# A change to a kernel

A Trainium2 kernel in raw Bass. Each change is traced through the code before it is run; then its result is given, and at the end why.

## The inputs

From the reference program:

~~~python
kernel_name = 'mk_xattn_ffn_d2_seqx_r8_659a2a'
~~~

The reference program's inputs, by name, type and shape:

~~~text
x: float32 [16, 56, 256]
ctx_2048: float32 [16, 1500, 256]
L0_xattn_Wq: float32 [256, 256]
L0_xattn_bq: float32 [256]
L0_xattn_Wkv: float32 [256, 512]
L0_xattn_bkv: float32 [512]
L0_xattn_Wp: float32 [256, 256]
L0_xattn_bp: float32 [256]
L0_ffn_gate_w: float32 [256, 32]
L0_ffn_wg: float32 [32, 256, 96]
L0_ffn_wu: float32 [32, 256, 96]
L0_ffn_wd: float32 [32, 96, 256]
L0_ffn_sg: float32 [256, 192]
L0_ffn_su: float32 [256, 192]
L0_ffn_sd: float32 [192, 256]
L1_xattn_decay: float32 []
L1_xattn_W_in: float32 [256, 256]
L1_xattn_b_in: float32 [256]
L1_xattn_W_out: float32 [256, 256]
L1_xattn_b_out: float32 [256]
L1_xattn_gamma: float32 [256]
L1_xattn_beta: float32 [256]
L1_ffn_router_w: float32 [8, 256]
L1_ffn_w1: float32 [8, 352, 256]
L1_ffn_w2: float32 [8, 256, 176]
~~~

## The kernel

This version passes the check below. Parts that the changes do not touch are left out, as marked.

~~~python
import math
from contextlib import ExitStack
import concourse.bass as bass
from concourse import mybir
BATCH, SEQ, DIM = 16, 56, 256
TOK = BATCH * SEQ
LCTX = 1500
NKEY = BATCH * LCTX
HEADS, HDIM = 16, 16
P = 128
NC = DIM // P
TT = 2 * SEQ
NTT = TOK // TT
HALF = TOK // 2
TPH = HALF // TT
KT = 125
GEN = 4
NGEN = NKEY // (KT * GEN)
GK = KT * GEN
CT = 24
CK = CT * KT
NCH = NKEY // CK
# ... lines 23 to 26 left out
PARTS = 3
HROWS = PARTS * HDIM
QROWS = HDIM + HROWS
SROWS = 6
MROWS = SROWS + HROWS
ROWS1 = 64
QUAD = 32
# ... lines 34 to 39 left out
BANK = 512
ROUND = 12582912.0
HALFWORD = 8388608.0 + 25600.0
OFFSET = 1024.0
QMAX = 127.0
EPS = 1e-5
LOG255 = math.log(255.0)
TINY = 1e-8
def build(nc, t):
    f32, bf16, f16 = mybir.dt.float32, mybir.dt.bfloat16, mybir.dt.float16
    ALU, ACT, AX = mybir.AluOpType, mybir.ActivationFunctionType, mybir.AxisListType
    pe, act, dve, pool, sp = nc.tensor, nc.scalar, nc.vector, nc.gpsimd, nc.sync
    ctx = ExitStack()
    stages = [ctx]
    def semaphore(name):
        return stages[-1].enter_context(nc.semaphore(name))
    def stage(program):
        with ExitStack() as own:
            stages.append(own)
            program()
            nc.all_engine_barrier()
            stages.pop()
    def two(name):
        return [semaphore(f"{name}{u}") for u in range(2)]
    def sbuf(st, name, shape, dt=f32):
        return st.enter_context(nc.sbuf_tensor(name, shape, dt))
    def psum(st, name, shape, dt=f32):
        return st.enter_context(nc.psum_tensor(name, shape, dt))
# ... lines 68 to 70 left out
    def dve_done(ins):
        ins.then_inc(dve_wrote, 1)
        dve.wait_ge(dve_wrote, 1).then_inc(dve_wrote, -1)
    def pool_done(ins):
        ins.then_inc(pool_wrote, 1)
        pool.wait_ge(pool_wrote, 1).then_inc(pool_wrote, -1)
# ... lines 77 to 81 left out
    t_rows = scratch("t_rows", (SROWS, HEADS * NKEY // KT, KT), bf16)
    q_rows = scratch("q_rows", (NROWS, TOK), bf16)
    q_scale = scratch("q_scale", (TOK, HEADS), f32)
    v_raw = scratch("v_raw", (NKEY // KT, KT, DIM), f32)
    v_int = scratch("v_int", (HEADS, NCH, KT, CT * HDIM), f16)
    v_sum = scratch("v_sum", (NCH, HEADS * CT * HDIM // P, P), f32)
# ... lines 88 to 94 left out
    ident = sbuf(ctx, "ident", [P, P])
    ident_b = sbuf(ctx, "ident_b", [P, P], bf16)
    resid = sbuf(ctx, "resid", [TT, NTT, DIM])
    v_scale = sbuf(ctx, "v_scale", [KT, DIM])
# ... lines 99 to 104 stand in the diff
            pool_done(pool.memset(ident[:, :], 0.0))
            pool.affine_select(out=ident[:, :], in_=ident[:, :], compare_op=ALU.not_equal, fill=1.0, base=0,
                               pattern=[[-1, P]], channel_multiplier=1).then_inc(ident_ready, 1)
        def dve_program():
            dve.wait_ge(ident_ready, 1).then_inc(ident_ready, -1)
            dve.tensor_copy(ident_b[:, :], ident[:, :]).then_inc(ident_b_ready, 1)
            dve.wait_ge(x_landed, 16).then_inc(x_landed, -16)
        def pe_program():
            pe.wait_ge(ident_b_ready, 1).then_inc(ident_b_ready, -1)
        def sp_program():
            sp.dma_start(resid[:, :, :], token_tiles(t["x"])).then_inc(x_landed, 16)
# ... lines 116 to 120 left out
    class LayerNorm:
# ... lines 122 to 127 left out
        def on_dve(self):
# ... lines 129 to 134 left out
            dve.tensor_scalar(self.std[:, :], self.mv[:, :, 1], EPS, None, ALU.add).then_inc(self.var_ready, 1)
# ... lines 136 to 160 left out
    def queries():
        st = ExitStack()
# ... lines 163 to 168 left out
        amax = sbuf(st, "q_amax", [TT, NTT * HEADS])
# ... lines 170 to 176 left out
        h_ready, h_turned, hT_ready, q_ready = (
            semaphore(n) for n in ("hq_ready", "hq_turned", "hTq_ready", "q_ready"))
# ... lines 179 to 182 left out
        def sp_program():
            sp.dma_start(wq[:, :, :], halves_of(t["L0_xattn_Wq"])).then_inc(wq_landed, 16)
            sp.dma_start(bq[:, :], bcast(t["L0_xattn_bq"], TT)).then_inc(bq_landed, 16)
            sp.wait_ge(scale_ready, 1).then_inc(scale_ready, -1)
            sp.dma_start(token_tiles(q_scale), scale[:, :].rearrange("p (t h) -> p t h", h=HEADS))\
              .then_inc(q_stored, 16)
            sp.wait_ge(rows_ready, 1).then_inc(rows_ready, -1)
            sp.dma_start(q_rows.rearrange("(b r) n -> r b n", r=P), rows[:, :, :]).then_inc(q_stored, 16)
            sp.wait_ge(q_stored, 32).then_inc(q_stored, -32)
        def act_program():
            norm.on_act()
        def pe_program():
            pe.wait_ge(h_ready, 1).then_inc(h_ready, -1)
            transpose_tokens(h, ps).then_inc(h_turned, 1)
            pe.wait_ge(wq_landed, 16).then_inc(wq_landed, -16)
            pe.wait_ge(hT_ready, 1).then_inc(hT_ready, -1)
            project_tokens(hT, wq, psp).then_inc(q_ready, 1)
            pe.wait_ge(parts_ready, 1).then_inc(parts_ready, -1)
            flat = parts[:, :, :, :].rearrange("p t h r -> p t (h r)")
            for b in range(NPAIR):
                if b >= 4:
                    pe.wait_ge(pair_copied, 1).then_inc(pair_copied, -1)
                for i in range(NTT):
                    last = pe.transpose(psr[b % 4][:, i * TT:(i + 1) * TT], flat[:, i, b * P:(b + 1) * P],
                                        ident_b[0:TT, 0:TT])
                last.then_inc(pair_turned, 1)
            pe.wait_ge(pair_copied, 3).then_inc(pair_copied, -3)
        def dve_program():
# ... lines 211 to 217 left out
            flat = q[:, :, :].rearrange("p t n -> p (t n)")
# ... lines 219 to 231 left out
            def part(i):
# ... lines 233 to 263 left out
    def keys_and_values():
        st = ExitStack()
        wkv = sbuf(st, "wkv", [P, NC, 2 * DIM])
        bkv = sbuf(st, "bkv", [KT, 2 * DIM])
        cx = [sbuf(st, f"cx{u}", [P, NC, GK]) for u in range(2)]
        kv = [sbuf(st, f"kv{u}", [KT, GEN, 2 * DIM]) for u in range(2)]
# ... lines 270 to 276 stand in the diff
        v_top = sbuf(st, "v_top", [KT, DIM])
        v_amax = sbuf(st, "v_amax", [KT, DIM])
        v_all = sbuf(st, "v_all", [KT, DIM])
        psk = psum(st, "ps_kv", [KT, GEN, BANK])
        pst = psum(st, "ps_krows", [P, NBLK, GEN, P], bf16)
# ... lines 282 to 284 left out
        v_ready, v_out = semaphore("v_ready"), two("v_out")
        kr_ready, kq_ready, kq_free = semaphore("kr_ready"), semaphore("kq_ready"), semaphore("kq_free")
# ... lines 287 to 296 left out
        def part(i, u):
            return parts[u][:, :, DIM:].rearrange("p t (h r) -> p t h r", r=HROWS)[:, :, :, i * HDIM:(i + 1) * HDIM]
        def per_head(x):
            return x[:, :].rearrange("p (t h o) -> p t h o", t=GEN, o=1).to_broadcast([KT, GEN, HEADS, HDIM])
# ... lines 301 to 308 left out
        def sp_program():
            def load_ctx(n, u):
                sp.dma_start(cx[u][:, :, :], ctxT[:, :, bass.ds(n * GK, GK)]).then_inc(cx_ld[u], 16)
            def step(n, u, load, more, before):
                sp.wait_ge(v_ready, 1).then_inc(v_ready, -1)
                sp.dma_start(v_raw[bass.ds(n * GEN, GEN), :, :].rearrange("t p d -> p t d"),
                             kv[u][:, :, DIM:]).then_inc(v_out[u], 16)
                sp.wait_ge(cx_free[u], 1).then_inc(cx_free[u], -1)
                if load:
                    load_ctx(n + 2, u)
            sp.dma_start(wkv[:, :, :], halves_of(t["L0_xattn_Wkv"])).then_inc(wkv_landed, 16)
            sp.dma_start(bkv[:, :], bcast(t["L0_xattn_bkv"], KT)).then_inc(bkv_landed, 16)
            for u in range(2):
                sp.sem_inc(v_out[u], 16)
            load_ctx(0, 0)
            load_ctx(1, 1)
            over_steps(sp, step)
            for u in range(2):
                sp.wait_ge(v_out[u], 16).then_inc(v_out[u], -16)
        def pe_program():
# ... lines 329 to 353 left out
            pe.wait_ge(kv_bank_free, GEN).then_inc(kv_bank_free, -GEN)
            pe.wait_ge(rows_free, 1).then_inc(rows_free, -1)
        def dve_program():
            def step(n, u, load, more, before):
                dve.wait_ge(v_out[u], 16).then_inc(v_out[u], -16)
                for i in range(GEN):
                    dve.wait_ge(kv_ready, 1).then_inc(kv_ready, -1)
                    last = dve.tensor_tensor(kv[u][:, i, :], psk[:, i, :], bkv[:, :], ALU.add)
                    if i < GEN - 1:
                        last.then_inc(kv_bank_free, 1)
                dve_done(last)
                dve.sem_inc(kv_bank_free, 1)
# ... lines 366 to 381 stand in the diff
            dve.wait_ge(bkv_landed, 16).then_inc(bkv_landed, -16)
            dve_done(dve.memset(v_amax[:, :], 0.0))
            dve.sem_inc(kv_bank_free, GEN)
            over_steps(dve, step)
            dve.wait_ge(kq_free, 2).then_inc(kq_free, -2)
# ... lines 387 to 390 left out
            dve_done(dve.reciprocal(v_inv[:, :], v_scale[:, :]))
        def pool_program():
            def step(n, u, load, more, before):
                q4, r4 = by_head(kq[u]), by_head(rest[u])
# ... lines 395 to 400 stand in the diff
                pool.wait_ge(high_ready, 1).then_inc(high_ready, -1)
                pool.tensor_tensor(r4, q4, part(0, u), ALU.subtract).then_inc(rest_ready, 1)
                pool.wait_ge(mid_ready, 1).then_inc(mid_ready, -1)
                pool.tensor_tensor(part(2, u), r4, part(1, u), ALU.subtract).then_inc(low_ready, 1)
            pool.sem_inc(kq_free, 2)
# ... lines 406 to 409 left out
        def act_program():
# ... lines 411 to 421 left out
            def step(n, u, load, more, before):
                act.wait_ge(kq_ready, 1).then_inc(kq_ready, -1)
                act.activation(part(0, u), by_head(kq[u]), ACT.Copy).then_inc(high_ready, 1)
                act.wait_ge(rest_ready, 1).then_inc(rest_ready, -1)
                act.activation(part(1, u), by_head(rest[u]), ACT.Copy).then_inc(mid_ready, 1)
# ... lines 427 to 437 left out
        sp_program()
        pe_program()
        dve_program()
        pool_program()
# ... lines 442 to 567 stand in the diff
    UNITS = NQB * NPIECE
    def attention():
        st = ExitStack()
        k1 = [sbuf(st, f"k1_{u}", [ROWS1 + HROWS, CK], bf16) for u in range(2)]
        k2 = [sbuf(st, f"k2_{u}", [MROWS, CK + P - KT], bf16) for u in range(2)]
        q1 = [sbuf(st, f"q1_{u}", [ROWS1 + HROWS, TOK], bf16) for u in range(2)]
        q2 = [sbuf(st, f"q2_{u}", [MROWS, TOK], bf16) for u in range(2)]
# ... lines 575 to 582 stand in the diff
        unit_max = sbuf(st, "unit_max", [QB, NQB, NCH * NPIECE])
        run_max = sbuf(st, "run_max", [QB, NQB])
        shift = sbuf(st, "shift", [QB, NQB])
        shift_parts = sbuf(st, "shift_parts", [QB, NQB, SROWS], bf16)
# ... lines 587 to 592 stand in the diff
        weight = sbuf(st, "weight", [P, LCTX])
        wsum = sbuf(st, "wsum", [P, 1])
# ... lines 595 to 602 left out
        mean = sbuf(st, "mean_state", [P, NC, BATCH])
# ... lines 604 to 609 stand in the diff
        e_wrote = semaphore("e_wrote")
        s2_ready, s1_ready, s1_free, head_stored = (
            semaphore(n) for n in ("s2_ready", "s1_ready", "s1_free", "head_stored"))
        e_ready, e_free, r_ready, r_free = (semaphore(n) for n in ("e_ready", "e_free", "r_ready", "r_free"))
        ones_ready, decay_landed, decay_ready = (semaphore(n) for n in ("ones_ready", "decay_landed", "decay_ready"))
        shift_ready, shift_turned, q2_ready = (semaphore(n) for n in ("shift_ready", "shift_turned", "q2_ready"))
        sums_done, av_ready, av_turned, out_ready = (
            semaphore(n) for n in ("sums_done", "av_ready", "av_turned", "out_ready"))
        bias_landed, w_landed, sq_landed = semaphore("bias_landed"), semaphore("w_landed"), semaphore("sq_landed")
        b_in_ready, x_sum_ready, mean_ready, proj_ready = (
            semaphore(n) for n in ("b_in_ready", "x_sum_ready", "mean_ready", "proj_ready"))
# ... lines 621 to 644 left out
        def sp_program():
            def load_queries(h, y):
                sp.wait_ge(q1_free[y], 1).then_inc(q1_free[y], -1)
                for i in range(PARTS):
                    lo = ROWS1 + i * HDIM
                    sp.dma_start(q1[y][lo:lo + HDIM, :], q_rows[bass.ds(h * QROWS, HDIM), :]).then_inc(q1_ld[y], 16)
# ... lines 651 to 654 left out
            def load_first(h, j, u):
                sp.wait_ge(k1_free[u], 1).then_inc(k1_free[u], -1)
                sp.dma_start(k1[u][ROWS1:ROWS1 + HROWS, :],
                             k_rows[bass.ds(h * HROWS + DIM, HROWS), bass.ds(j * CK, CK)]).then_inc(k1_ld[u], 16)
            def load_second(h, j, u):
                sp.wait_ge(k2_free[u], 1).then_inc(k2_free[u], -1)
                for i in range(PARTS):
                    lo = SROWS + i * HDIM
                    sp.dma_start(k2[u][lo:lo + HDIM, 0:CK],
                                 k_rows[bass.ds(h * HDIM, HDIM), bass.ds(j * CK, CK)]).then_inc(k2_ld[u], 16)
# ... lines 665 to 669 left out
            def load_values(h, j, u):
# ... lines 671 to 674 left out
                blocks = CT * HDIM // P
                sp.dma_start(zt[u][ONES_ROW:ONES_ROW + 1, :, 0:HDIM],
                             v_sum[bass.ds(j, 1), bass.ds(h * blocks, blocks), :]
                             .rearrange("j b (t d) -> j (b t) d", d=HDIM)).then_inc(v_ld[u], 16)
# ... lines 679 to 688 stand in the diff
                    if h1 is not None and head_start:
                        load_queries(h1, y)
                        load_scaled_queries(h1, y)
# ... lines 692 to 698 stand in the diff
            for u in range(2):
# ... lines 700 to 710 left out
        def pe_program():
# ... lines 712 to 733 left out
            def sums(i, u, head_end=False):
# ... lines 735 to 743 left out
                last.then_inc(r_free, 2)
# ... lines 745 to 750 left out
                if head_end:
                    pe_done(last)
                    pe.sem_inc(e_free, 2)
                    pe.sem_inc(sums_done, 1)
                else:
                    last.then_inc(e_free, 2)
# ... lines 757 to 767 left out
            def shift_rows():
                pe.wait_ge(shift_ready, 1).then_inc(shift_ready, -1)
                for lo in (0, 4):
                    ps = turn.next()
                    pe.wait_ge(s1_free, 1).then_inc(s1_free, -1)
                    for b in range(lo, min(lo + 4, NQB)):
# ... lines 774 to 784 stand in the diff
                        pe.wait_ge(q2_ld[1 - y], 16).then_inc(q2_ld[1 - y], -16)
                        pe.wait_ge(q2_ready, 1).then_inc(q2_ready, -1)
                    if second:
                        pe.wait_ge(k2_ld[u], 64).then_inc(k2_ld[u], -64)
                    for i in range(CT):
# ... lines 790 to 802 left out
                                n += 1
# ... lines 804 to 809 stand in the diff
                            clear_sums()
                            if finished is not None:
                                turn_sums()
                        if first and last and i == CT - 2:
                            shift_rows()
                        if second and i % 2 and i > LAG:
                            sums(i - 1 - LAG, u)
# ... lines 817 to 824 stand in the diff
            for i in range(CT - LAG, CT, 2):
                sums(i, 1, head_end=(i == CT - 2))
# ... lines 827 to 841 left out
        def act_program():
            def scores(i, u, v_used):
                if i == 0:
                    act.wait_ge(sk_ld[u], 16).then_inc(sk_ld[u], -16)
                if i % 2 == 0:
                    act.wait_ge(e_free, 2).then_inc(e_free, -2)
# ... lines 848 to 852 left out
            def copy_sums():
                act.wait_ge(sums_done, 1).then_inc(sums_done, -1)
                act.activation(av[:, :], psav[:, 0:HALF], ACT.Copy).then_inc(av_ready, 1)
            def store_head(hd):
# ... lines 857 to 865 stand in the diff
                        if head_start and finished is not None:
                            if i == LAG:
# ... lines 868 to 874 stand in the diff
            copy_sums()
            store_head(HEADS - 1)
            act.wait_ge(head_stored, 16).then_inc(head_stored, -16)
            act.wait_ge(e_free, SLOTS).then_inc(e_free, -SLOTS)
            act.sem_inc(v_free[1], 1)
        def dve_program():
# ... lines 881 to 925 left out
            def weigh_context(b, u):
                dve.wait_ge(cb_ld[u], 16).then_inc(cb_ld[u], -16)
                for c in range(NC):
                    dve_done(dve.tensor_tensor_reduce(out=prod[:, :], in0=cb[u][:, c, :], in1=keep[:, :], scale=1.0,
                                                      scalar=0.0, op0=ALU.mult, op1=ALU.add,
# ... lines 931 to 940 stand in the diff
                            piece(n, u, j, y, last)
                            n += 1
                        if i == LAG + 1 and second and head_start and finished is not None:
                            head_result(turn.next())
                        if first and last and i == end - 1:
# ... lines 946 to 951 stand in the diff
                over_chunks(dve, chunk)
            for u in range(2):
# ... lines 954 to 956 left out
                dve.sem_inc(q1_free[u], 1)
# ... lines 958 to 973 stand in the diff
            dve.wait_ge(bias_landed, 32).then_inc(bias_landed, -32)
            dve.tensor_scalar(b_in[:, :], b_in[:, :], wsum[:, 0:1], None, ALU.mult).then_inc(b_in_ready, 1)
# ... lines 976 to 982 left out
        def pool_program():
            def rounded(i):
                pool.wait_ge(e_ready, 1).then_inc(e_ready, -1)
                if i % 2 == 0:
# ... lines 987 to 992 stand in the diff
                pool_done(pool.memset(zt[u][:, :, :], 0.0))
# ... lines 994 to 1002 stand in the diff
            pool.wait_ge(r_free, SLOTS).then_inc(r_free, -SLOTS)
        sp_program()
        pe_program()
        act_program()
# ... lines 1007 to 1010 left out
    def experts(st, tag, hT, comb, acc, n_exp, f, w_gu, w_dn):
# ... lines 1012 to 1020 left out
        gu_ready, up_free, gate_ready, hid_ready, dn_ready, dn_read = (
            semaphore(n + tag) for n in ("gu_ready", "up_free", "gate_ready", "hid_ready", "dn_ready", "dn_read"))
# ... lines 1023 to 1028 left out
        def sp_program():
            def load_gu(x, u):
                sp.dma_start(gu_w[u][:, :, :].rearrange("p c n -> p (c n)"),
                             w_gu[bass.ds(x, 1), :, :].rearrange("e p n -> (e p) n")).then_inc(gu_ld[u], 16)
# ... lines 1033 to 1049 left out
        def pe_program():
# ... lines 1051 to 1073 left out
        def act_program():
            def hidden():
                act.wait_ge(gu_ready, 1).then_inc(gu_ready, -1)
                act.activation(gate[:, :, :], psg[:, :, 0:HALF], ACT.Silu).then_inc(gate_ready, 1)
            hidden()
            over_experts(act, lambda x, u, left: hidden() if left != 1 else None)
        def dve_program():
# ... lines 1081 to 1123 left out
    def first_block():
        st, s2 = ExitStack(), ExitStack()
# ... lines 1126 to 1143 left out
        def sp_program():
            sp.dma_start(wp[:, :, :], halves_of(t["L0_xattn_Wp"])).then_inc(w_landed, 16)
            sp.dma_start(gw[:, :, :], halves_of(t["L0_ffn_gate_w"])).then_inc(w_landed, 16)
            sp.dma_start(bp[:, :], bcast(t["L0_xattn_bp"], TT)).then_inc(bp_landed, 16)
            sp.dma_start(h[:, :, :], token_tiles(attn_rows)).then_inc(attn_landed, 16)
        def pe_program():
            pe.wait_ge(a_ready, 1).then_inc(a_ready, -1)
            transpose_tokens(h, ps).then_inc(a_turned, 1)
            pe.wait_ge(w_landed, 32).then_inc(w_landed, -32)
            pe.wait_ge(aT_ready, 1).then_inc(aT_ready, -1)
            project_tokens(hT, wp, psp).then_inc(a_proj, 1)
            pe.wait_ge(h_ready, 1).then_inc(h_ready, -1)
            transpose_tokens(h, ps).then_inc(h_turned, 1)
            pe.wait_ge(hT_ready, 1).then_inc(hT_ready, -1)
            project_tokens(hT, gw, psp, N_EXP0).then_inc(gated, 1)
        def act_program():
            norm.on_act()
            act.wait_ge(pad_ready, 1).then_inc(pad_ready, -1)
            act.wait_ge(gated, 1).then_inc(gated, -1)
            act.activation(score[:, :, PAD0:], psp[:, :, 0:N_EXP0], ACT.Sigmoid).then_inc(score_ready, 1)
        def dve_program():
# ... lines 1165 to 1194 left out
    def second_block():
        st, s2 = ExitStack(), ExitStack()
# ... lines 1197 to 1214 left out
        rw_landed, gb_landed, sel_ready, summed = (
            semaphore(n) for n in ("rw_landed", "gb_landed", "sel_ready", "summed"))
        h_ready, h_turned, hT_ready, routed = (semaphore(n) for n in ("h1_ready", "h1_turned", "hT1_ready", "routed"))
        diff_ready, exp_ready = semaphore("diff_ready"), semaphore("exp_ready")
        def sp_program():
            sp.dma_start(rw[:, :, :], halves_of(t["router_wT"])).then_inc(rw_landed, 16)
            sp.dma_start(gamma[:, :], bcast(t["L1_xattn_gamma"], TT)).then_inc(gb_landed, 16)
            sp.dma_start(beta[:, :], bcast(t["L1_xattn_beta"], TT)).then_inc(gb_landed, 16)
# ... lines 1223 to 1228 left out
        def pe_program():
            pe.wait_ge(sel_ready, 1).then_inc(sel_ready, -1)
            for i in range(NTT):
                last = pe.matmul(psp[:, i, :], sel[:, i * TT:(i + 1) * TT], summary[:, :], start=True, stop=True)
            last.then_inc(summed, 1)
            pe.wait_ge(h_ready, 1).then_inc(h_ready, -1)
            transpose_tokens(h, ps).then_inc(h_turned, 1)
            pe.wait_ge(rw_landed, 16).then_inc(rw_landed, -16)
            pe.wait_ge(hT_ready, 1).then_inc(hT_ready, -1)
            project_tokens(hT, rw, psp, N_EXP1).then_inc(routed, 1)
        def act_program():
            norm_z.on_act()
            norm_y.on_act()
            norm_1.on_act()
            act.wait_ge(diff_ready, 1).then_inc(diff_ready, -1)
            act.activation(diff[:, :, :], diff[:, :, :], ACT.Exp).then_inc(exp_ready, 1)
        def dve_program():
# ... lines 1246 to 1289 left out
        both = np.concatenate([g, u], axis=2)
# ... lines 1291 to 1321 left out
~~~

## The check

Each version is built for the chip and then run in the instruction-level simulator with its race detector on. The run must end, and the outputs must be finite and agree with the reference within bounds. A version can fail by a data race, a semaphore race, a deadlock, NaN or inf, wrong values, a read of memory that it has not written, or a refusal by the build. The simulator fills memory that was never written with NaN and refuses most reads of bytes that still belong to an earlier tile.

## Change 1, to the kernel above

~~~diff
--- before.py
+++ after.py
@@ -99,6 +99,7 @@
     summary = sbuf(ctx, "summary", [BATCH, DIM])
     v_inv = sbuf(ctx, "v_inv", [KT, DIM])
     k_scale = sbuf(ctx, "k_scale", [KT, HEADS, NKEY // KT])
+    t_parts = sbuf(ctx, "t_parts", [KT, PARTS, HEADS, NKEY // KT], bf16)
     def constants():
         ident_ready, ident_b_ready, x_landed = semaphore("ident_ready"), semaphore("ident_b_ready"), semaphore("x_landed")
         def pool_program():
@@ -270,7 +271,8 @@
         kq = [sbuf(st, f"kq{u}", [KT, GEN, DIM]) for u in range(2)]
         rest = [sbuf(st, f"krest{u}", [KT, GEN, DIM]) for u in range(2)]
         scaled = [sbuf(st, f"k_scaled{u}", [KT, GEN * DIM]) for u in range(2)]
-        amax = sbuf(st, "k_amax", [KT, GEN * HEADS])
+        amax = [sbuf(st, f"k_amax{u}", [KT, GEN * HEADS]) for u in range(2)]
+        t_rest = sbuf(st, "t_rest", [KT, GEN * HEADS])
         scales = [sbuf(st, f"k_scale{u}", [KT, GEN * HEADS]) for u in range(2)]
         parts = [sbuf(st, f"kparts{u}", [KT, GEN, NROWS], bf16) for u in range(2)]
         rows = [sbuf(st, f"krows{u}", [P, NBLK, GK], bf16) for u in range(2)]
@@ -366,16 +368,16 @@
                 dve.sem_inc(cx_free[u], 1)
                 dve.sem_inc(v_ready, 1)
                 kg = kv[u][:, :, 0:DIM].rearrange("p t (h d) -> p t h d", d=HDIM)
-                dve.tensor_reduce(amax[:, :].rearrange("p (t h) -> p t h", t=GEN), kg, axis=AX.X,
+                dve.wait_ge(kq_free, 1).then_inc(kq_free, -1)
+                dve.tensor_reduce(amax[u][:, :].rearrange("p (t h) -> p t h", t=GEN), kg, axis=AX.X,
                                   op=ALU.max, apply_absolute_value=True)
                 dve_done(dve.tensor_reduce(v_top[:, :], kv[u][:, :, DIM:].rearrange("p t d -> p d t"), axis=AX.X,
                                            op=ALU.max, apply_absolute_value=True))
-                dve.wait_ge(kq_free, 1).then_inc(kq_free, -1)
-                dve.tensor_scalar(scales[u][:, :], amax[:, :], 1.0 / QMAX, TINY, ALU.mult, ALU.max)
+                dve.tensor_scalar(scales[u][:, :], amax[u][:, :], 1.0 / QMAX, TINY, ALU.mult, ALU.max)
                 dve_done(dve.tensor_tensor(v_amax[:, :], v_amax[:, :], v_top[:, :], ALU.max))
-                dve_done(dve.reciprocal(amax[:, :], scales[u][:, :]))
+                dve_done(dve.reciprocal(amax[u][:, :], scales[u][:, :]))
                 k4 = scaled[u][:, :].rearrange("p (t h d) -> p t h d", t=GEN, d=HDIM)
-                dve_done(dve.tensor_tensor(k4, kg, per_head(amax), ALU.mult))
+                dve_done(dve.tensor_tensor(k4, kg, per_head(amax[u]), ALU.mult))
                 dve.wait_ge(parts_free, 1).then_inc(parts_free, -1)
                 dve.tensor_scalar(parts[u][:, :, 0:DIM], scaled[u][:, :].rearrange("p (t n) -> p t n", t=GEN),
                                   ROUND, ROUND, ALU.add, ALU.subtract).then_inc(kr_ready, 1)
@@ -395,6 +397,13 @@
                 pool.wait_ge(kr_ready, 1).then_inc(kr_ready, -1)
                 pool.tensor_copy(k_scale[:, :, bass.ds(n * GEN, GEN)].rearrange("p h t -> p t h"),
                                  scales[u][:, :].rearrange("p (t h) -> p t h", t=GEN))
+                inv, left = (x[:, :].rearrange("p (t h) -> p t h", t=GEN) for x in (amax[u], t_rest))
+                high, mid, low = (t_parts[:, i, :, bass.ds(n * GEN, GEN)].rearrange("p h t -> p t h")
+                                  for i in range(PARTS))
+                pool_done(pool.tensor_copy(high, inv))
+                pool_done(pool.tensor_tensor(left, inv, high, ALU.subtract))
+                pool_done(pool.tensor_copy(mid, left))
+                pool.tensor_tensor(low, left, mid, ALU.subtract)
                 pool_done(pool.tensor_tensor(q4, ints(u), per_head(scales[u]), ALU.mult))
                 pool.sem_inc(kq_ready, 1)
                 pool.sem_inc(kq_free, 1)
@@ -442,126 +451,6 @@
         act_program()
         st.close()
     stage(keys_and_values)
-    def quantise_values():
-        st = ExitStack()
-        vf = [sbuf(st, f"vf{u}", [KT, CT, DIM]) for u in range(2)]
-        vq = [sbuf(st, f"vq{u}", [KT, HEADS, CT, HDIM], f16) for u in range(2)]
-        less = sbuf(st, "less", [KT, 1], f16)
-        NB = HEADS * CT * HDIM // P
-        sums = sbuf(st, "v_sums", [P, NB])
-        sums_t = sbuf(st, "v_sums_t", [NB, P])
-        NT = HEADS * NKEY // KT
-        NTB = NT // P
-        inv = sbuf(st, "k_inv", [KT, NT])
-        tparts = sbuf(st, "t_parts", [KT, PARTS, NT], bf16)
-        trows = sbuf(st, "t_rows_sb", [P, PARTS, NTB, KT], bf16)
-        ps_sum = psum(st, "ps_vsum", [P, BANK])
-        ps_sum_t = psum(st, "ps_vsum_t", [P, BANK])
-        ps_t = [psum(st, f"ps_trows{i}", [P, 8, P], bf16) for i in range(2)]
-        vf_ld, vf_free, vq_out = two("vf_ld"), two("vf_free"), two("vq_out")
-        vq_ready, less_ready = two("vq_ready"), semaphore("less_ready")
-        sums_ready, sums_copied, sums_turned, sums_out, sums_stored = (
-            semaphore(n) for n in ("vs_ready", "vs_copied", "vs_turned", "vs_out", "vs_stored"))
-        vq_summed = two("vq_summed")
-        t_ready, t_turned, t_copied, t_stored = (
-            semaphore(n) for n in ("t_ready", "t_turned", "t_copied", "t_stored"))
-        def sp_program():
-            with sp.Fori(0, NCH // 2) as i:
-                for u in range(2):
-                    sp.wait_ge(vf_free[u], 1).then_inc(vf_free[u], -1)
-                    sp.dma_start(vf[u][:, :, :], v_raw[bass.ds((i * 2 + u) * CT, CT), :, :]
-                                 .rearrange("t p d -> p t d")).then_inc(vf_ld[u], 16)
-            for u in range(2):
-                sp.wait_ge(vf_free[u], 1).then_inc(vf_free[u], -1)
-            sp.wait_ge(t_copied, NTB * PARTS // 8).then_inc(t_copied, -(NTB * PARTS // 8))
-            for r, part in enumerate((0, 0, 0, 1, 1, 2)):
-                sp.dma_start(t_rows[r].rearrange("(b q) k -> q b k", q=P), trows[:, part, :, :]).then_inc(t_stored, 16)
-            sp.wait_ge(t_stored, 16 * SROWS).then_inc(t_stored, -16 * SROWS)
-        def pe_program():
-            pe.wait_ge(t_ready, 1).then_inc(t_ready, -1)
-            for n in range(NTB * PARTS // 8):
-                if n >= 2:
-                    pe.wait_ge(t_copied, n - 1)
-                for i in range(8):
-                    part, b = divmod(n * 8 + i, NTB)
-                    last = pe.transpose(ps_t[n % 2][:, i, 0:KT], tparts[:, part, b * P:(b + 1) * P],
-                                        ident_b[0:KT, 0:KT])
-                last.then_inc(t_turned, 1)
-            pe.wait_ge(less_ready, 1).then_inc(less_ready, -1)
-            with pe.Fori(0, NCH // 2):
-                for u in range(2):
-                    pe.wait_ge(vq_ready[u], 1).then_inc(vq_ready[u], -1)
-                    flat = vq[u][:, :, :, :].rearrange("p h t d -> p (h t d)")
-                    for b in range(NB):
-                        last = pe.matmul(ps_sum[:, b:b + 1], flat[:, b * P:(b + 1) * P], less[:, :],
-                                         start=True, stop=True)
-                    last.then_inc(sums_ready, 1)
-                    pe.wait_ge(sums_copied, 1).then_inc(sums_copied, -1)
-                    pe.wait_ge(turned_free, 1).then_inc(turned_free, -1)
-                    pe.transpose(ps_sum_t[0:NB, 0:P], sums[:, :], ident[:, :]).then_inc(sums_turned, 1)
-            pe.wait_ge(turned_free, 1).then_inc(turned_free, -1)
-        def dve_program():
-            for u in range(2):
-                dve.sem_inc(vf_free[u], 1)
-                dve.sem_inc(vq_summed[u], 1)
-            flat = k_scale[:, :, :].rearrange("p h t -> p (h t)")
-            dve_done(dve.reciprocal(inv[:, :], flat))
-            dve_done(dve.tensor_copy(tparts[:, 0, :], inv[:, :]))
-            dve_done(dve.tensor_tensor(inv[:, :], inv[:, :], tparts[:, 0, :], ALU.subtract))
-            dve_done(dve.tensor_copy(tparts[:, 1, :], inv[:, :]))
-            dve.tensor_tensor(tparts[:, 2, :], inv[:, :], tparts[:, 1, :], ALU.subtract).then_inc(t_ready, 1)
-            dve.memset(less[:, :], -1.0).then_inc(less_ready, 1)
-            with dve.Fori(0, NCH // 2):
-                for u in range(2):
-                    dve.wait_ge(vf_ld[u], 16).then_inc(vf_ld[u], -16)
-                    dve_done(dve.tensor_tensor(vf[u][:, :, :], vf[u][:, :, :],
-                                               v_inv[:, :].rearrange("p (o d) -> p o d", o=1)
-                                               .to_broadcast([KT, CT, DIM]), ALU.mult))
-                    dve.wait_ge(vq_out[u], 16).then_inc(vq_out[u], -16)
-                    dve.wait_ge(vq_summed[u], 1).then_inc(vq_summed[u], -1)
-                    dve_done(dve.tensor_scalar(vq[u][:, :, :, :].rearrange("p h t d -> p t h d"),
-                                               vf[u][:, :, :].rearrange("p t (h d) -> p t h d", d=HDIM),
-                                               ROUND, ROUND, ALU.add, ALU.subtract))
-                    dve.sem_inc(vf_free[u], 1)
-                    dve.sem_inc(vq_out_ready, 1)
-                    dve.sem_inc(vq_ready[u], 1)
-                    dve.wait_ge(sums_ready, 1).then_inc(sums_ready, -1)
-                    dve.sem_inc(vq_summed[u], 1)
-                    dve.tensor_copy(sums[:, :], ps_sum[:, 0:NB]).then_inc(sums_copied, 1)
-            for u in range(2):
-                dve.wait_ge(vq_summed[u], 1).then_inc(vq_summed[u], -1)
-        def act_program():
-            for n in range(NTB * PARTS // 8):
-                act.wait_ge(t_turned, 1).then_inc(t_turned, -1)
-                part, b = divmod(n * 8, NTB)
-                act.activation(trows[:, part, b:b + 8, :], ps_t[n % 2][:, :, 0:KT], ACT.Copy).then_inc(t_copied, 1)
-            for u in range(2):
-                act.sem_inc(vq_out[u], 16)
-            act.sem_inc(sums_stored, 16)
-            act.sem_inc(turned_free, 1)
-            with act.Fori(0, NCH // 2) as i:
-                for u in range(2):
-                    act.wait_ge(vq_out_ready, 1).then_inc(vq_out_ready, -1)
-                    act.dma_start(v_int.rearrange("h j p n -> p h j n")[:, :, bass.ds(i * 2 + u, 1), :],
-                                  vq[u][:, :, :, :].rearrange("p h t d -> p h (t d)")
-                                  .rearrange("p h (o n) -> p h o n", o=1)).then_inc(vq_out[u], 16)
-                    act.wait_ge(sums_turned, 1).then_inc(sums_turned, -1)
-                    act.wait_ge(sums_stored, 16).then_inc(sums_stored, -16)
-                    act.activation(sums_t[:, :], ps_sum_t[0:NB, 0:P], ACT.Copy).then_inc(sums_out, 1)
-                    act.wait_ge(sums_out, 1).then_inc(sums_out, -1)
-                    act.sem_inc(turned_free, 1)
-                    act.dma_start(v_sum[bass.ds(i * 2 + u, 1), :, :].rearrange("o b n -> (o b) n"), sums_t[:, :])\
-                       .then_inc(sums_stored, 16)
-            for u in range(2):
-                act.wait_ge(vq_out[u], 16).then_inc(vq_out[u], -16)
-            act.wait_ge(sums_stored, 16).then_inc(sums_stored, -16)
-        vq_out_ready, turned_free = semaphore("vq_out_ready"), semaphore("vs_turned_free")
-        sp_program()
-        pe_program()
-        dve_program()
-        act_program()
-        st.close()
-    stage(quantise_values)
     SLOTS = 8
     LAG = 4
     START = 2
@@ -575,8 +464,9 @@
         sk = [sbuf(st, f"sk{u}", [KT, CT]) for u in range(2)]
         vt = [sbuf(st, f"vt{u}", [KT, CT, HDIM], f16) for u in range(2)]
         zt = [sbuf(st, f"zt{u}", [P, CT, WIDE]) for u in range(2)]
-        e = [sbuf(st, f"e{i}", [P, 2, HALF]) for i in range(SLOTS)]
-        r = [sbuf(st, f"r{i}", [KT, 2, HALF]) for i in range(SLOTS)]
+        er = sbuf(st, "er", [P, 2 * SLOTS, 2, HALF])
+        e = [er[:, i, :, :] for i in range(SLOTS)]
+        r = [er[0:KT, SLOTS + i, :, :] for i in range(SLOTS)]
         fold = sbuf(st, "fold", [P, 2 * QUAD])
         zeros = sbuf(st, "zeros", [KT, HALF], bf16)
         sq = sbuf(st, "sq", [QB, NQB, HEADS])
@@ -587,6 +477,17 @@
         av = sbuf(st, "av", [P, HALF])
         inv_z = sbuf(st, "inv_z", [TT, TPH, 2])
         head_out = sbuf(st, "head_out", [TT, NTT, HDIM])
+        s1st = ExitStack()
+        flat = er[0:KT, :, :, :].rearrange("p s g n -> p (s g n)")
+        vf = [flat[:, u * CT * DIM:(u + 1) * CT * DIM].rearrange("p (t d) -> p t d", d=DIM) for u in range(2)]
+        vq = [sbuf(s1st, f"vq{u}", [KT, HEADS, CT, HDIM], f16) for u in range(2)]
+        less = sbuf(s1st, "less", [KT, 1], f16)
+        VB = HEADS * CT * HDIM // P
+        sums_sb = sbuf(s1st, "v_sums", [P, VB])
+        sums_t = sbuf(s1st, "v_sums_t", [VB, P])
+        TB = HEADS * NKEY // KT // P
+        t_rows_sb = sbuf(s1st, "t_rows_sb", [P, PARTS, TB, KT], bf16)
+        s1st.close()
         decay = sbuf(st, "decay", [P, 1])
         keep = sbuf(st, "keep", [P, LCTX])
         ones_c = sbuf(st, "ones_c", [P, LCTX])
@@ -604,6 +505,15 @@
         ps1 = [psum(st, f"ps_sweep1_{i}", [P, BANK]) for i in range(3)]
         ps2 = [psum(st, f"ps_sweep2_{i}", [P, 2, BANK]) for i in range(2)]
         psav = psum(st, "ps_av", [P, BANK])
+        ps_t = [x[:, 0, :].bitcast(bf16).rearrange("p (i k) -> p i k", k=P) for x in ps2]
+        ps_sum, ps_sum_t = psav[:, 0:VB], psav[0:VB, P:2 * P]
+        vf_ld, vf_free, vq_out, vq_ready = (
+            two(n) for n in ("vf_ld", "vf_free", "vq_out", "vq_ready"))
+        vs_ready, vs_copied, vs_turned, vs_out, vs_stored, less_ready = (
+            semaphore(n) for n in ("vs_ready", "vs_copied", "vs_turned", "vs_out", "vs_stored", "less_ready"))
+        vr_ready, vr_wrote, v_all_stored = semaphore("vr_ready"), semaphore("vr_wrote"), semaphore("v_all_stored")
+        t_turned, t_copied, t_copied_in, t_stored = (
+            semaphore(n) for n in ("t_turned", "t_copied", "t_copied_in", "t_stored"))
         k1_ld, k1_free, k2_ld, k2_free, sk_ld, v_ld, v_free, q1_ld, q1_free, q2_ld, q2_free, cb_ld, cb_free = (
             two(n) for n in ("k1_ld", "k1_free", "k2_ld", "k2_free", "sk_ld", "v_ld", "v_free",
                              "q1_ld", "q1_free", "q2_ld", "q2_free", "cb_ld", "cb_free"))
@@ -679,10 +589,22 @@
             def load_context(b, u):
                 sp.wait_ge(cb_free[u], 1).then_inc(cb_free[u], -1)
                 sp.dma_start(cb[u][:, :, :], ctxT[:, :, bass.ds(b * LCTX, LCTX)]).then_inc(cb_ld[u], 16)
+            def load_raw_values(j, u):
+                sp.wait_ge(vf_free[u], 1).then_inc(vf_free[u], -1)
+                sp.dma_start(vf[u], v_raw[bass.ds(j * CT, CT), :, :].rearrange("t p d -> p t d")).then_inc(vf_ld[u], 16)
+            def store_t_rows():
+                for n in range(TB * PARTS // 8):
+                    sp.wait_ge(t_copied, 1).then_inc(t_copied, -1)
+                    part, b = divmod(n * 8, TB)
+                    for r in ((0, 1, 2), (3, 4), (5,))[part]:
+                        sp.dma_start(t_rows[r].rearrange("(b q) k -> q b k", q=P)[:, b:b + 8, :],
+                                     t_rows_sb[:, part, b:b + 8, :]).then_inc(t_stored, 16)
             def head(h1, h2, finished, y):
                 def chunk(j, u, head_start, last):
                     if h1 is not None:
                         load_first(h1, j, u)
+                    if h2 is None:
+                        load_raw_values(j, u)
                     if h2 is not None:
                         load_second(h2, j, u)
                         load_values(h2, j, u)
@@ -692,7 +614,12 @@
                     if h1 is None:
                         load_context(j * 2, 0)
                         load_context(j * 2 + 1, 1)
+                if h2 is not None and finished is None:
+                    sp.wait_ge(v_all_stored, 1).then_inc(v_all_stored, -1)
+                    sp.wait_ge(t_stored, 16 * SROWS * TB // 8).then_inc(t_stored, -16 * SROWS * TB // 8)
                 over_chunks(sp, chunk)
+                if h2 is None:
+                    store_t_rows()
             sp.dma_start(decay[:, :], bcast(t["L1_xattn_decay"], P)).then_inc(decay_landed, 16)
             sp.dma_start(sq[:, :, :], q_scale.rearrange("(b p) h -> p b h", p=QB)).then_inc(sq_landed, 16)
             over_heads(sp, head)
@@ -774,11 +701,30 @@
                         last = pe.matmul(ps[0:SROWS, (b - lo) * QB:(b - lo + 1) * QB], shift_parts[:, b, :],
                                          ident_b[:, :], start=True, stop=True, tile_position=(0, 0))
                     last.then_inc(shift_turned, 1)
+            def turn_t_rows(n):
+                for i in range(8):
+                    part, b = divmod(n * 8 + i, TB)
+                    flat = t_parts[:, part, :, :].rearrange("p h t -> p (h t)")
+                    last = pe.transpose(ps_t[n % 2][:, i, 0:KT], flat[:, b * P:(b + 1) * P], ident_b[0:KT, 0:KT])
+                last.then_inc(t_turned, 1)
+            def sum_values(u):
+                pe.wait_ge(vq_ready[u], 1).then_inc(vq_ready[u], -1)
+                flat = vq[u][:, :, :, :].rearrange("p h t d -> p (h t d)")
+                for b in range(VB):
+                    last = pe.matmul(ps_sum[:, b:b + 1], flat[:, b * P:(b + 1) * P], less[:, :],
+                                     start=True, stop=True)
+                last.then_inc(vs_ready, 1)
+            def turn_value_sums():
+                pe.wait_ge(vs_copied, 1).then_inc(vs_copied, -1)
+                pe.transpose(ps_sum_t, sums_sb[:, :], ident[:, :]).then_inc(vs_turned, 1)
             def head(h1, h2, finished, y):
                 first, second = h1 is not None, h2 is not None
                 def chunk(j, u, head_start, last):
                     n = 0
                     at, end = span_of(second, head_start, last)
+                    if not second and head_start:
+                        turn_t_rows(0)
+                        turn_t_rows(1)
                     if first and head_start:
                         pe.wait_ge(q1_ld[y], 48).then_inc(q1_ld[y], -48)
                     if second and head_start:
@@ -804,6 +750,10 @@
                         while n < todo:
                             piece(n, u, y)
                             n += 1
+                        if not second and not head_start and i == CT // 2:
+                            sum_values(1 - u)
+                        if not second and not head_start and i == CT // 2 + 2:
+                            turn_value_sums()
                         if i == LAG + 1 and second and head_start:
                             if finished is not None:
                                 pe.wait_ge(av_ready, 1).then_inc(av_ready, -1)
@@ -817,8 +767,16 @@
                         elif second and i % 2 and (not head_start or finished is not None):
                             sums(i - 1 - LAG + CT, 1 - u, head_end=head_start and i == LAG - 1)
                 over_chunks(pe, chunk)
+                if not second:
+                    for n in range(2, TB * PARTS // 8):
+                        pe.wait_ge(t_copied_in, 1).then_inc(t_copied_in, -1)
+                        turn_t_rows(n)
+                    pe.wait_ge(t_copied_in, 2).then_inc(t_copied_in, -2)
+                    sum_values(1)
+                    turn_value_sums()
+                    pe.wait_ge(ones_ready, 1).then_inc(ones_ready, -1)
             pe.wait_ge(fold_ready, 1).then_inc(fold_ready, -1)
-            pe.wait_ge(ones_ready, 1).then_inc(ones_ready, -1)
+            pe.wait_ge(less_ready, 1).then_inc(less_ready, -1)
             over_heads(pe, head)
             for i in (CT - 2, CT - 1):
                 exponentials(i, 1, 1, True)
@@ -857,9 +815,40 @@
                 act.wait_ge(out_ready, 1).then_inc(out_ready, -1)
                 act.dma_start(token_tiles(attn_rows)[:, :, bass.ds(hd * HDIM, HDIM)],
                               head_out[:, :, :]).then_inc(head_stored, 16)
+            def copy_t_rows(n):
+                act.wait_ge(t_turned, 1).then_inc(t_turned, -1)
+                part, b = divmod(n * 8, TB)
+                act.activation(t_rows_sb[:, part, b:b + 8, :], ps_t[n % 2][:, :, 0:KT], ACT.Copy).then_inc(t_wrote, 1)
+                act.wait_ge(t_wrote, 1).then_inc(t_wrote, -1)
+                act.sem_inc(t_copied, 1)
+                act.sem_inc(t_copied_in, 1)
+            def copy_value_sums(j):
+                act.wait_ge(vs_ready, 1).then_inc(vs_ready, -1)
+                act.activation(sums_sb[:, :], ps_sum, ACT.Copy).then_inc(vs_copied, 1)
+                act.wait_ge(vs_turned, 1).then_inc(vs_turned, -1)
+                act.wait_ge(vs_stored, 16).then_inc(vs_stored, -16)
+                act.activation(sums_t[:, :], ps_sum_t, ACT.Copy).then_inc(vs_out, 1)
+                act.wait_ge(vs_out, 1).then_inc(vs_out, -1)
+                act.dma_start(v_sum[bass.ds(j, 1), :, :].rearrange("o b n -> (o b) n"), sums_t[:, :])\
+                   .then_inc(vs_stored, 16)
+            def whole_values(j, u):
+                act.wait_ge(vq_out[u], 16).then_inc(vq_out[u], -16)
+                act.wait_ge(vr_ready, 1).then_inc(vr_ready, -1)
+                act.activation(vq[u][:, :, :, :].rearrange("p h t d -> p t h d"),
+                               vf[u].rearrange("p t (h d) -> p t h d", d=HDIM), ACT.Copy, bias=-ROUND)\
+                   .then_inc(vr_wrote, 1)
+                act.wait_ge(vr_wrote, 1).then_inc(vr_wrote, -1)
+                act.sem_inc(vf_free[u], 1)
+                act.sem_inc(vq_ready[u], 1)
+                act.dma_start(v_int.rearrange("h j p n -> p h j n")[:, :, bass.ds(j, 1), :],
+                              vq[u][:, :, :, :].rearrange("p h t d -> p h (t d)")
+                              .rearrange("p h (o n) -> p h o n", o=1)).then_inc(vq_out[u], 16)
             def head(h1, h2, finished, y):
                 def chunk(j, u, head_start, last):
                     if h2 is None:
+                        whole_values(j, u)
+                        if not head_start:
+                            copy_value_sums(j - 1)
                         return
                     for i in range(CT):
                         scores(i, u, not head_start or finished is not None)
@@ -868,7 +857,22 @@
                                 copy_sums()
                             if i == LAG + 4:
                                 store_head(finished)
+                if h2 is None:
+                    copy_t_rows(0)
+                    copy_t_rows(1)
                 over_chunks(act, chunk)
+                if h2 is None:
+                    for n in range(2, TB * PARTS // 8):
+                        copy_t_rows(n)
+                    copy_value_sums(NCH - 1)
+                    for u in range(2):
+                        act.wait_ge(vq_out[u], 16).then_inc(vq_out[u], -16)
+                    act.wait_ge(vs_stored, 16).then_inc(vs_stored, -16)
+                    act.sem_inc(v_all_stored, 1)
+            t_wrote = semaphore("t_wrote")
+            for u in range(2):
+                act.sem_inc(vq_out[u], 16)
+            act.sem_inc(vs_stored, 16)
             act.wait_ge(decay_landed, 16).then_inc(decay_landed, -16)
             act.activation(decay[:, :], decay[:, :], ACT.Sigmoid).then_inc(decay_ready, 1)
             over_heads(act, head)
@@ -931,10 +935,17 @@
                                                       accum_out=csum[:, c:c + 1]))
                 dve.sem_inc(cb_free[u], 1)
                 dve_done(dve.tensor_copy(ctx_sum[:, :, bass.ds(b, 1)], csum[:, :].rearrange("p (c o) -> p c o", o=1)))
+            def weights():
+                dve_done(dve.memset(ones_c[:, :], 1.0))
+                dve.wait_ge(decay_ready, 1).then_inc(decay_ready, -1)
+                dve_done(dve.tensor_scalar(keep[:, :], ones_c[:, :], decay[:, 0:1], None, ALU.mult))
+                dve_done(dve.tensor_tensor_scan(weight[:, :], keep[:, :], ones_c[:, :], 0.0, ALU.mult, ALU.add))
+                dve_done(dve.tensor_reduce(wsum[:, :], weight[:, :], axis=AX.X, op=ALU.add))
+                dve_done(dve.tensor_copy(keep[:, :], weight[:, ::-1]))
             def head(h1, h2, finished, y):
                 first, second = h1 is not None, h2 is not None
                 def chunk(j, u, head_start, last):
-                    n, turned = 0, None
+                    n = 0
                     at, end = span_of(second, head_start, last)
                     for i in range(CT):
                         while first and n < pieces(i, at, end):
@@ -946,6 +957,8 @@
                             shifts(h1)
                         if first and last and i == CT - 2:
                             shift_rows(y)
+                    if not first and head_start:
+                        weights()
                     if not first:
                         weigh_context(j * 2, 0)
                         weigh_context(j * 2 + 1, 1)
@@ -958,16 +971,9 @@
                 dve.sem_inc(q2_free[u], 1)
                 dve.sem_inc(cb_free[u], 1)
             dve.sem_inc(s1_free, 3)
-            dve.sem_inc(e_free, SLOTS)
-            dve.sem_inc(r_free, SLOTS)
+            dve.memset(less[:, :], -1.0).then_inc(less_ready, 1)
             dve.sem_inc(head_stored, 16)
             dve.tensor_tensor(fold[:, :], ident[:, 0:2 * QUAD], ident[:, 2 * QUAD:], ALU.add).then_inc(fold_ready, 1)
-            dve_done(dve.memset(ones_c[:, :], 1.0))
-            dve.wait_ge(decay_ready, 1).then_inc(decay_ready, -1)
-            dve_done(dve.tensor_scalar(keep[:, :], ones_c[:, :], decay[:, 0:1], None, ALU.mult))
-            dve_done(dve.tensor_tensor_scan(weight[:, :], keep[:, :], ones_c[:, :], 0.0, ALU.mult, ALU.add))
-            dve_done(dve.tensor_reduce(wsum[:, :], weight[:, :], axis=AX.X, op=ALU.add))
-            dve_done(dve.tensor_copy(keep[:, :], weight[:, ::-1]))
             dve.wait_ge(sq_landed, 16).then_inc(sq_landed, -16)
             over_heads(dve, head)
             head_result(turn.next())
@@ -987,6 +993,11 @@
                     pool.wait_ge(r_free, 2).then_inc(r_free, -2)
                 pool.tensor_scalar(r[i % SLOTS][:, :, :], e[i % SLOTS][0:KT, :, :], 1.0, HALFWORD, ALU.mult, ALU.add)\
                     .then_inc(r_ready, 1)
+            def scaled_values(u):
+                pool.wait_ge(vf_ld[u], 16).then_inc(vf_ld[u], -16)
+                pool_done(pool.tensor_tensor(vf[u], vf[u], v_inv[:, :].rearrange("p (o d) -> p o d", o=1)
+                                             .to_broadcast([KT, CT, DIM]), ALU.mult))
+                pool.tensor_scalar(vf[u], vf[u], 1.0, ROUND, ALU.mult, ALU.add).then_inc(vr_ready, 1)
             pool_done(pool.memset(zeros[:, :], 0.0))
             for u in range(2):
                 pool_done(pool.memset(k2[u][:, CK:], 0.0))
@@ -994,9 +1005,17 @@
                 pool_done(pool.memset(zt[u][:, :, HDIM:], 1.0))
                 pool_done(pool.affine_select(out=zt[u][:, :, HDIM:], in_=zt[u][:, :, HDIM:], compare_op=ALU.is_ge,
                                              fill=0.0, base=KT - 1, pattern=[[0, CT]], channel_multiplier=-1))
-            for i in range(SLOTS):
-                pool_done(pool.memset(e[i][3 * QUAD:, :, :], OFFSET))
+            for u in range(2):
+                pool.sem_inc(vf_free[u], 1)
+            with pool.Fori(0, NCH // 2):
+                for u in range(2):
+                    scaled_values(u)
+            for u in range(2):
+                pool.wait_ge(vf_free[u], 1).then_inc(vf_free[u], -1)
+            pool_done(pool.memset(er[3 * QUAD:, 0:SLOTS, :, :], OFFSET))
             pool.sem_inc(ones_ready, 1)
+            pool.sem_inc(e_free, SLOTS)
+            pool.sem_inc(r_free, SLOTS)
             with pool.Fori(0, HEADS * NCH):
                 for i in range(CT):
                     rounded(i)
~~~

### Trace

1. Hunks in order.
- `t_parts` [125,3,16,192] bf16 becomes a kernel-long buffer.
- `amax` is doubled and `t_rest` added; the `kq_free` wait moves ahead of the reduce.
- Pool splits `amax[u]` into three parts.
- Stage `quantise_values` is removed.
- `e` and `r` become views of one `er`.
- `vf` aliases `er`. `vq`, `less`, `sums_sb`, `sums_t` and `t_rows_sb` are allocated in `s1st`, which closes before `decay`, `keep` and `ones_c` are allocated.
- `ps_t` aliases `ps2`; `ps_sum` and `ps_sum_t` alias `psav`; new semaphores.
- SP loads `vf` and stores the t rows; PE turns and sums; ACT copies and stores.
- DVE moves the weight computation into `weights()`, in the head with `h1` None.
- Pool scales the values, then fills `er` and raises `ones_ready`, `e_free` and `r_free`.

2. Key splitting. Can DVE rewrite `amax[u]` while Pool reads it? DVE waits `kq_free` before `tensor_reduce(amax[u]...)`. Pool raises `kq_free` after the split and after `pool_done` on the q4 product. The start value is 2, so step n waits for step n-2, the last user of that u. The `low` subtract has no wait of its own, but the q4 `pool_done` follows it, before the next write of `t_rest`. Each lane reads only its own partitions, so the Q7 cores do not cross. Pool reads the reciprocal after `kr_ready`, raised after DVE's `dve_done`. Closed.

3. `er`. Its bytes are 16*2*448*4 = 57344 per partition, the old sum of `e` and `r`. `vf` takes 2*24*256 = 12288 of 14336 elements. Could the OFFSET memset hit live `vf` data? Pool first waits one `vf_free[u]` per buffer. Per u: one seed plus four ACT increments make 5, and SP takes 4. When Pool leaves its loop, the last `vf_ld[u]` has arrived, so SP has taken all four; only ACT's last release remains. ACT's exponentials wait `e_free`, raised after the `pool_done` of the memset. Closed.

4. t rows. TB = 16*24000/125/128 = 24, so there are 9 groups. PE turns 0 and 1, waits one `t_copied_in` for each of n = 2..8, then 2: total 9, as ACT raises. `divmod(n*8, 24)` never straddles a part. SP issues 3*3 + 3*2 + 3*1 = 18 DMAs, 288 counts; it waits 16*6*24/8 = 288. `ps_t` views 512 fp32 as 1024 bf16 = 8*128. A unit-step row of 125 is odd: the Trainium skill's PSUM page says an odd-count 2-byte transpose zeroes the next half-word, here column 125, which no copy reads. Closed.

5. `vq` reuse. Chunk j on ACT runs `whole_values(j, u)`, then `copy_value_sums(j - 1)`. At j = 2, `vq[0]` still held chunk 0; chunk 1 ran `copy_value_sums(0)`, which waited `vs_ready` from PE's sums of chunk 0. The `vq_out[0]` wait covers the store. At the end, chunk 7 is summed by `sum_values(1)`. Closed for the bytes.

6. `psav` bank. Does anything order PE's `sum_values(j)` after ACT's read of `ps_sum_t` for chunk j-1? PE waits only `vq_ready` for chunk j. ACT raises that in `whole_values(j)`, before `copy_value_sums(j - 1)`. The two touch columns 0:48 and 128:256 of one bank, on shared partitions. The next transpose is safe, because `vs_copied` for j follows `vs_out` for j-1 on ACT, but the matmul is not ordered by a printed line. Nearly a whole PE chunk separates them in time (i = 14 of chunk j to i = 12 of chunk j+1). The bytes are disjoint. This is a possible bank conflict under a bank-level ordering check, not a certain overlap.

7. Overlay by `s1st.close()`. Which later tensors share bytes with `vq`? The stack is closed before `decay = sbuf(st, "decay", [P, 1])`, so `decay` takes the first freed bytes, those of `vq[0]`, which is 16*24*16*2 = 12288 bytes long. `keep` (6000) and `ones_c` (6000) follow in the same region.

8. Are `keep` and `ones_c` written late enough? `weights()` runs at `not first and head_start`, the last head. By then ACT has waited for both `vq_out` and raised `v_all_stored`, which SP waited before the second sweep's loads. Those tensors are safe.

9. Is `decay` also written late? No. SP issues `sp.dma_start(decay[:, :], ...)` before `over_heads`. ACT runs `act.activation(decay[:, :], decay[:, :], ACT.Sigmoid)` before `over_heads(act, head)`. Then the first head calls `whole_values(0, 0)`, which writes all of `vq[0]` on partitions 0..124, repeated at j = 2, 4, 6. No printed line reloads `decay`. In `weights()`, DVE waits `decay_ready`, satisfied since the start, and reads `decay[:, 0:1]`.

10. What value is read? The four bytes are `vq[0]` at head 0, token block 0, d = 0 and 1, from chunk 6: two fp16 integers up to 127 in size, the second in the high half. fp16 3.0 is 0x4200, giving an fp32 near 32; fp16 30 is 0x4F80, near 4e9. Only 0 and ±1 give a magnitude below 1. Partitions 125..127 keep the sigmoid.

11. What follows? `tensor_tensor_scan(weight, keep, ones_c, 0.0, mult, add)` computes state*decay + 1 over 1500 columns. A multiplier of 32 passes the fp32 range in about 26 steps. Most of the 125 partitions therefore give inf, or inf of alternating sign. The reduce into `wsum` gives inf or NaN, and `weigh_context` multiplies the context by `keep`, the reversed `weight`.

12. Is this a race instead? ACT writes both `decay` and `vq[0]`, with ACT waits such as `t_wrote` between; ScalarE's queue is strict FIFO per the Trainium skill's PSUM page. DVE's read follows through the long chain of step 8. The clobber is ordered, so it is not a race.

13. Remaining places. `zt` and `k2` memsets precede the `vf_free` seeds and so reach `v_all_stored` before the second sweep. `less` is written by DVE and waited by PE through `less_ready`. The SBUF total cannot be formed from the printed lines.

14. Ranking. The overwritten `decay` occurs on every schedule and, if its read is let through, likely drives the scan to inf. The `psav` ordering gap is met earlier, but depends on bank-level detection. The forecast is inf or NaN, with a data race as the second candidate.

Verdict before the run: it produces NaN or inf (chance of passing: 6 in 100).

### Result

The version failed with a data race.

~~~text
PsumBankConflict: PSUM bank conflict (core 0): PE WRITE(ps_av) and the earlier Activation READ(ps_av) both use PSUM bank 7, partitions 0-31, and nothing orders them: the earlier instruction is Activation instruction #202 and engine PE is only synchronized with Activation instructions through #201.
Prior Instruction I-7050 : ACT Activation out=[dt.float32@v_sums_t_set:[[128, 48], [1, 128]]] in=[dt.float32@ps_av_set+128:[[512, 48], [1, 128]], 0, 1, 0] func=ActivationFunctionType.Copy  update:S[vs_out]++1
Current Instruction I-2178 :  PE Matmult out=[dt.float32@ps_av_set:[[512, 128], [1, 1]]] in=[dt.float16@less_set:[[1, 125], [1, 1]], dt.float16@vq1_set:[[6144, 125], [1, 128]]] start_tensor_calc=True stop_tensor_calc=True tile_size=(128, 128) tile_position=(0, 0) 
  Fi
~~~

## Trying a fix

Step 6 found this: I-2178, PE's `vq1` sum, is unordered after I-7050, ACT instruction #202, the `vs_out` read in bank 7; PE knows ACT through #201. The message is cut at "Fi". Step 9's early-written `decay` shares storage freed too soon, so it is mended too.

~~~diff
--- before.py
+++ after.py
@@ -478,4 +478,5 @@
         inv_z = sbuf(st, "inv_z", [TT, TPH, 2])
         head_out = sbuf(st, "head_out", [TT, NTT, HDIM])
+        decay = sbuf(st, "decay", [P, 1])
         s1st = ExitStack()
         flat = er[0:KT, :, :, :].rearrange("p s g n -> p (s g n)")
@@ -489,5 +490,4 @@
         t_rows_sb = sbuf(s1st, "t_rows_sb", [P, PARTS, TB, KT], bf16)
         s1st.close()
-        decay = sbuf(st, "decay", [P, 1])
         keep = sbuf(st, "keep", [P, LCTX])
         ones_c = sbuf(st, "ones_c", [P, LCTX])
@@ -847,7 +847,7 @@
                 def chunk(j, u, head_start, last):
                     if h2 is None:
-                        whole_values(j, u)
                         if not head_start:
                             copy_value_sums(j - 1)
+                        whole_values(j, u)
                         return
                     for i in range(CT):
~~~

ACT now waits `vs_out` for chunk j-1 before raising `vq_ready` for chunk j, so PE's next sum follows the read. PE sums chunk j-1 during chunk j and needs chunk j's values only later, so no wait cycle appears. Counts stay equal. `decay` leaves the bytes of `vq[0]` at the cost of one small slot beside them. An early write to a left-out overlaid tensor, or another hidden ordering gap, remains the main risk. Chance of passing: 70 in 100.

The patched version passed the check.

The pass confirms the order that PE's next sum lacked. It does not test the `decay` move alone, and the patched version was not run on a chip. The patch cures the conflict with more order than needed: ACT's copy into `vq`, its `vf_free` release and the `v_int` store of chunk j now also wait for chunk j-1's sums to be turned and copied. A separate semaphore from ACT's read to PE's `sum_values` would keep that overlap.

## Why change 1 failed

The Trainium skill's PSUM page decides the case: two engines on one bank and quadrant at once raise `PSUM_COLLISION`, disjoint columns included. Before the change, `ps_vsum` and `ps_vsum_t` were separate tensors of one bank each, and PE waited `turned_free` before it overwrote the transpose. After it, both lie in `psav`, and at the pair reported PE's sum waits only for `vq_ready`, which ACT raises before it reads the previous chunk's turned sums. A chip would be harmed if the accesses overlap; most of a chunk's work normally separates them, so an overlap there is possible, not certain (not run).

The trace in hindsight. Step 6 found the exact pair and the missing order. Its "PE waits only `vq_ready`" does not hold for chunk 7: before that sum PE also waits for all nine `t_copied_in` counts, and ACT raises the last seven after its read for chunk 6. Step 14 then ranked it below `decay`, because it "depends on bank-level detection". That was set aside although the check counts a data race as a failure, and the skill page guards PSUM by bank and quadrant, not by address. Certainty of overlap was weighed where only missing order counts. The first unordered pair arises at chunk 1's sums, while the overwritten `decay` is first read in the last head, so the race is met first on the printed order.

Steps 7 to 11 describe a second fault that the patched version also removes, by allocating `decay` before `s1st`. No run reached its predicted inf. Step 11 is loose: by step 10 the second fp16 value, in the high half, decides the size, and no step shows how the integers are distributed, so "Most of the 125 partitions" is unsupported.

To carry over. When two engines access the same PSUM bank in the same 32-partition quadrant, check that each pair of their accesses is ordered, reads included, whichever columns each uses. Packing a sum and a transpose into one bank makes such pairs. Rank such an unordered pair by when it is first met, not by how likely the overlap is.
